# A change to a kernel

A Trainium2 kernel in raw Bass. Each change is traced through the code before it is run; then its result is given, and at the end why.

## The inputs

The reference program's inputs, by name, type and shape:

~~~text
x: float32 [32, 32, 256]
cond_2048: float32 [32, 256]
L0_cond_W_ih: float32 [256, 768]
L0_cond_W_hh: float32 [256, 768]
L0_cond_b_ih: float32 [768]
L0_cond_b_hh: float32 [768]
L0_attn_Wq: float32 [2048, 256]
L0_attn_Wk: float32 [2048, 256]
L0_attn_Wv: float32 [2048, 256]
L0_attn_Wo: float32 [256, 2048]
L0_attn_bo: float32 [256]
L0_cond2_b: float32 [256]
L0_ffn_router_w: float32 [8, 256]
L0_ffn_w1: float32 [8, 256, 128]
L0_ffn_w2: float32 [8, 256, 128]
L0_ffn_w3: float32 [8, 128, 256]
~~~

## The kernel

This version passes the check below. Parts that the changes do not touch are left out, as marked.

~~~python
from contextlib import ExitStack
import concourse.bass as bass
from concourse import mybir
F32 = mybir.dt.float32
F16 = mybir.dt.float16
U32 = mybir.dt.uint32
ALU = mybir.AluOpType
ACT = mybir.ActivationFunctionType
AX = mybir.AxisListType
P = 128
BATCH, STEPS, DIM = 32, 32, 256
TOKENS = BATCH * STEPS
KC = DIM // P
HEADS, HEAD_DIM = 32, 64
HALF = HEAD_DIM // 2
PER_GROUP = P // HALF
GROUPS = HEADS // PER_GROUP
CB = 4
CW = DIM // CB
TILE_B = P // STEPS
TILES = TOKENS // P
BH = BATCH // 2
TH = TOKENS // 2
TILES_H = TILES // 2
HP = PER_GROUP // 2
VW = PER_GROUP * HEAD_DIM
EXPERTS, FF = 8, 128
CH_GROUPS = DIM // CB
QUARTERS = 4
QB = BATCH // QUARTERS
QT = TOKENS // QUARTERS
QTILES = QT // P
TOTAL = QUARTERS * EXPERTS
HALF_FIRST = ((0, 0), (0, 1), (1, 0), (1, 1))
CHANNELS_FIRST = ((0, 0), (1, 0), (0, 1), (1, 1))
Y_PIECES = ((0, 0, BH), (0, BH, BATCH), (1, 0, QB), (1, QB, BH), (1, BH, BATCH))
Y_FIRST = 3
X2_LAST = 4 * (GROUPS - 1)
SPLIT = 256.0
STATE_SCALE = -2.0
QK_COLS = KC * 2 * DIM
V_COLS = KC * VW
WO_COLS = HP * DIM
W1_COLS = EXPERTS * KC * FF
W3_COLS = EXPERTS * DIM
RW_COLS = KC * EXPERTS
QK_AT = 0
QK1_AT = QK_AT + QK_COLS
V_AT = QK1_AT + QK_COLS
WO_AT = V_AT + V_COLS
WO_LAST_AT = QK1_AT
RW_AT = WO_AT + WO_COLS
# ... lines 53 to 55 left out
USED_COLS = W3_AT + W3_COLS
A_LOOPS = STEPS // 2
A_SPLIT, A_SPLIT_2, A_SPLIT_END = 3, 9, A_LOOPS - 2
SPLITS = A_SPLIT_END - A_SPLIT
SPLIT_STEP = -(-USED_COLS // SPLITS)
SPLIT_COLS = SPLIT_STEP * SPLITS
X_FIRST = 4
R, N, Z = range(3)
WARM = 20
KEEP_C = 4
ROT = 6
TAB_MASK = ROT * STEPS
TAB_IDENT = TAB_MASK + STEPS
TAB_IOTA = TAB_IDENT + P
TAB_COLS = TAB_IOTA + EXPERTS
def block_kernel(nc: bass.Bass, x_t, h0, w_ih, w_hh, gate_bias, w_first, w_qk, w_v, w_o, bo, tables, w_conv, conv_b, out):
    ctx = ExitStack()
    with ctx:
        def sb(name, shape, dt=F32):
            return ctx.enter_context(nc.sbuf_tensor(name, shape, dt))
        def pb(name, shape):
            return ctx.enter_context(nc.psum_tensor(name, shape, F32))
        def sem(name):
            return ctx.enter_context(nc.semaphore(name))
        ps_s = pb("ps_s", [P, 2, 512])
        ps_qk = pb("ps_qk", [P, 4, 512])
        ps_o = pb("ps_o", [P, 2, 512])
# ... lines 83 to 105 left out
        raw_o = sb("raw_o", [P, WO_COLS])
        tab = sb("tab", [P, TAB_COLS])
        bo_s = sb("bo_s", [P, KC])
        conv_bs = sb("conv_bs", [P, KC])
        k_bd = sb("k_bd", [P, 2, BATCH, PER_GROUP, STEPS])
        v_s = sb("v_s", [P, TILES, VW])
        soft = sb("soft", [P, 2, TILES_H * PER_GROUP, STEPS])
        stats = sb("stats", [P, 2, 3, TILES_H * PER_GROUP])
        turned = sb("turned", [P, 2, TILES_H * PER_GROUP, STEPS])
        p_bd = sb("p_bd", [P, 2, TILES_H * PER_GROUP, P])
        o_hi = sb("o_hi", [P, HP, TOKENS], F16)
        o_lo = sb("o_lo", [P, HP, TOKENS], F16)
        qk_cols = 2 * TOKENS
        q_s = arena[:, 0:qk_cols].rearrange("p (a b t) -> p a b t", a=2, b=BATCH)
        k_s = arena[:, qk_cols:2 * qk_cols].rearrange("p (a b t) -> p a b t", a=2, b=BATCH)
        prods = arena[:, 2 * qk_cols:4 * qk_cols].rearrange("p (u n c) -> p u n c", u=2, n=2)
        gru_room = turned[:, :, :, :].rearrange("p a r t -> p (a r t)")
        keptT, freshT = (gru_room[:, n * CW:(n + 1) * CW] for n in range(2))
        whh_half = soft[:, :, :, :].rearrange("p a r t -> p a (r t)")[:, :, 0:KC * CB * CW]
        def by_batch(a):
            return a.rearrange("p (k b) -> p k b", k=KC)
# ... lines 127 to 135 left out
        at = 3 * qk_cols
# ... lines 137 to 152 left out
        iota = tab[:, TAB_IOTA:TAB_IOTA + EXPERTS]
        def qk_w(w, at, pair, k):
            a = at + (k * 2 + pair) * DIM
            return w[:, a:a + DIM]
        def v_w(w, k):
            return w[:, V_AT + k * VW:V_AT + (k + 1) * VW]
        gate_r = ps_s[:, 0, 0:CW]
        bias_n = bias16[:, :].rearrange("p (a n c) -> p a n c", a=2, n=2)[:, :, 0, :]
        def bank_z(u):
            return ps_s[:, 1, :] if u == 0 else ps_qk[:, 3, :]
        def update(u):
            return bank_z(u)[:, CW:2 * CW]
        def gate_n(u):
            return ps_o[:, u, 0:2 * CW].rearrange("p (a c) -> p a c", a=2)
        def scores(half):
            return ps_s[:, half, :].rearrange("p (r t) -> p r t", t=STEPS)
        def sums(e):
            return ps_o[:, e % 4, :] if e % 4 < 2 else ps_qk[:, e % 4, :]
        def last_sums(q):
            return ps_qk[:, 3 - 2 * q, 0:DIM]
        def attended_in(g, half):
            return ps_s if isinstance(g, int) and (g, half) == (GROUPS - 1, 1) else ps_o
        def over(table, n):
            return table.rearrange("p (o t) -> p o t", o=1).broadcast_to([P, n, STEPS])
        h0_loaded = sem("h0_loaded")
        x_first_loaded = sem("x_first_loaded")
        wih_loaded = sem("wih_loaded")
        whh_loaded = [sem(f"whh_loaded{part}") for part in range(2)]
        none_kept = sem("none_kept")
        bias_loaded = sem("bias_loaded")
        x_loaded = sem("x_loaded")
        first_loaded = [sem(f"first_loaded{part}") for part in range(2)]
        consts_loaded = sem("consts_loaded")
        qk_loaded = sem("qk_loaded")
        v_loaded = sem("v_loaded")
        o_loaded = sem("o_loaded")
        warm_ready = sem("warm_ready")
        ones_ready = sem("ones_ready")
        bias_headed = sem("bias_headed")
        bias_ready = sem("bias_ready")
        k_diag_zeroed = sem("k_diag_zeroed")
        pool_set = sem("pool_set")
        x_ready = sem("x_ready")
        x_projected = sem("x_projected")
        reset_gates = sem("reset_gates")
        cand_gates = sem("cand_gates")
        update_gates = sem("update_gates")
        reset_ready = sem("reset_ready")
        update_ready = sem("update_ready")
        reset_done = sem("reset_done")
        cand_summed = sem("cand_summed")
# ... lines 204 to 227 left out
        scored = sem("scored")
        masked = sem("masked")
        max_ready = sem("max_ready")
        shifted = sem("shifted")
        exp_ready = sem("exp_ready")
        sum_ready = sem("sum_ready")
        rsum_ready = sem("rsum_ready")
        prob_ready = sem("prob_ready")
        prob_turned = sem("prob_turned")
        prob_spread = sem("prob_spread")
        attended = sem("attended")
        o_headed = sem("o_headed")
        o_split = sem("o_split")
        o_projected = sem("o_projected")
        conv_loaded = sem("conv_loaded")
        conv_w_headed = sem("conv_w_headed")
        conv_w_split = sem("conv_w_split")
        conv_bd_dve = sem("conv_bd_dve")
        conv_bd_pool = sem("conv_bd_pool")
# ... lines 247 to 275 left out
        def _(sp):
            sp.dma_start(bias_raw[:, :], gate_bias).then_inc(bias_loaded, 16)
            sp.dma_start(wih, w_ih).then_inc(wih_loaded, 16)
            sp.dma_start(whh[:, R], w_hh[:, R]).then_inc(whh_loaded[0], 16)
            sp.dma_start(whh[:, N:Z + 1], w_hh[:, N:Z + 1]).then_inc(whh_loaded[1], 16)
            sp.dma_start(xT[:, :, X_FIRST:STEPS, :], x_t[:, :, X_FIRST:STEPS, :]).then_inc(x_loaded, 16)
            sp.wait_ge(update_gates, 2)
            for part in range(2):
                cut = (A_SPLIT_2 - A_SPLIT) * SPLIT_STEP
                cols = slice(cut) if part == 0 else slice(cut, SPLIT_COLS)
                sp.dma_start(arena[:, cols], w_first[:, cols]).then_inc(first_loaded[part], 16)
            sp.dma_start(tab[:, :], tables).then_inc(consts_loaded, 16)
            sp.dma_start(conv_bs[:, :], conv_b).then_inc(consts_loaded, 16)
            sp.dma_start(bo_s[:, :], bo).then_inc(consts_loaded, 16)
            def load(raw, w, at, loaded):
                sp.dma_start(raw[:, :], w[bass.ds(at, 1)].rearrange("o p c -> p (o c)")).then_inc(loaded, 16)
            load(raw_qk, w_qk, 0, qk_loaded)
            load(raw_v, w_v, 0, v_loaded)
            load(raw_o, w_o, 0, o_loaded)
            sp.wait_ge(update_gates, STEPS)
            sp.dma_start(conv_raw, w_conv).then_inc(conv_loaded, 16)
            with sp.Fori(1, GROUPS - 2) as j:
                sp.wait_ge(qk_w_ready, j)
                load(raw_qk, w_qk, j, qk_loaded)
                sp.wait_ge(v_w_ready, j)
                load(raw_v, w_v, j, v_loaded)
                sp.wait_ge(o_w_ready, j + 1)
                load(raw_o, w_o, j, o_loaded)
            sp.wait_ge(v_w_ready, GROUPS - 2)
            load(raw_v, w_v, GROUPS - 2, v_loaded)
            sp.wait_ge(o_w_ready, GROUPS - 1)
            load(raw_o, w_o, GROUPS - 2, o_loaded)
            with sp.Fori(0, QUARTERS - 1) as n:
                sp.wait_ge(combined, n * EXPERTS + EXPERTS)
                sp.dma_start(out[bass.ds(n, 1)].rearrange("o q p c -> p (o q) c"), out_f[:, bass.ds(n * QTILES, QTILES), :])\
                    .then_inc(stored, 16)
            for q in range(QTILES):
                sp.wait_ge(tile_done, q + 1)
                sp.dma_start(out[QUARTERS - 1, q], out_f[:, (QUARTERS - 1) * QTILES + q, :]).then_inc(stored, 16)
            sp.wait_ge(stored, 16 * (QUARTERS - 1 + QTILES))
        @block.tensor
        def _(pe):
            def three(ps, a_hi, a_lo, b_hi, b_lo, first, last):
                pe.matmul(ps, a_lo, b_hi, start=first, stop=False)
                pe.matmul(ps, a_hi, b_lo, start=False, stop=False)
                return pe.matmul(ps, a_hi, b_hi, start=False, stop=last)
            def add_input(bank, cols, gate, u):
                for k in range(KC):
                    for c in range(CB):
                        mm = pe.matmul(bank[BATCH * c:BATCH * (c + 1), cols], x_now[:, u, k, :], wih[:, gate, k, c, :],
                                       start=False, stop=False, skip_group_check=True)
                return mm
            def add_state(bank, cols, rows, w, ks=range(KC), last=True):
                for k in ks:
                    for c in range(CB):
                        mm = pe.matmul(bank[BATCH * c:BATCH * (c + 1), cols], rows[:, k, :], w[:, k, c, :],
                                       start=False, stop=last and k == KC - 1, skip_group_check=True)
                return mm
            def gru_inputs(t, u):
                pe.wait_ge(reset_ready, t + 1)
                pe.matmul(gate_r, ones16[:, :], bias16[:, CW:2 * CW], start=True, stop=False, skip_group_check=True)
                pe.matmul(bank_z(u)[:, 0:CW], ones16[:, :], bias16[:, 3 * CW:4 * CW], start=True, stop=False, skip_group_check=True)
                pe.matmul(gate_n(u), ones16[:, :], bias_n, start=True, stop=False, skip_group_check=True)
                pe.wait_ge(x_ready, t + 1)
                add_input(ps_s[:, 0, :], slice(0, CW), R, u)
                add_input(bank_z(u), slice(0, CW), Z, u)
                add_input(ps_o[:, u, :], slice(0, CW), N, u).then_inc(x_projected, 1)
            def gru_state(t, u):
                half = whh_half.rearrange("p n (k c g) -> p n k c g", k=KC, c=CB)
                pe.wait_ge(kept_turned, t + 1)
                add_state(ps_s[:, 0, :], slice(0, CW), by_batch(keptT), half[:, 0], last=False)
                add_state(ps_o[:, u, :], slice(CW, 2 * CW), by_batch(keptT), half[:, 1], ks=range(1), last=False)
                pe.wait_ge(fresh_turned, t + 1)
                add_state(ps_s[:, 0, :], slice(0, CW), by_batch(freshT), whh[:, R]).then_inc(reset_gates, 1)
                add_state(ps_o[:, u, :], slice(CW, 2 * CW), by_batch(keptT), half[:, 1], ks=range(1, KC), last=False)
                add_state(ps_o[:, u, :], slice(CW, 2 * CW), by_batch(freshT), whh[:, N]).then_inc(cand_gates, 1)
                pe.wait_ge(state_ready, t + 1)
                add_state(bank_z(u), slice(0, CW), stateT[:, 1 - u], whh[:, Z]).then_inc(update_gates, 1)
            def project_part(pair, part, steps):
                cols = slice(part * P, part * P + P)
                for k in range(KC):
                    mm = three(ps_qk[:, 2 * pair + part, :].rearrange("p (b t) -> p b t", b=BH)[:, :, steps],
                               qk_w(w_hi, QK_AT, pair, k)[:, cols], qk_w(w_lo, QK_AT, pair, k)[:, cols],
                               hs_hi[:, k, 0:BH, steps], hs_lo[:, k, 0:BH, steps], k == 0, k == KC - 1)
                return mm
            def keep_clock(products, bank):
                for n in range(products):
                    pe.matmul(bank, warm[:, 0:P], warm[:, :], start=True, stop=True)
# ... lines 364 to 378 left out
            for part in range(2):
                mm = project_part(0, part, slice(STEPS - 2, STEPS))
            mm.then_inc(qk_projected, 1)
            pe.wait_ge(fresh_ready, STEPS + 1)
            for part in range(2):
                mm = project_part(1, part, slice(0, STEPS))
            mm.then_inc(qk_projected, 1)
            def project_qk(j, half, pairs=range(2)):
                at = QK1_AT if isinstance(j, int) and j == 1 else QK_AT
                for pair in pairs:
                    if half == 1 or (isinstance(j, int) and j == 1):
                        pe.wait_ge(qk_products, j * 4 + (2 * half + pair - 1))
                    for part in range(2):
                        for k in range(KC):
                            cols = slice(part * P, part * P + P)
                            mm = three(ps_qk[:, 2 * pair + part, :],
                                       qk_w(w_hi, at, pair, k)[:, cols], qk_w(w_lo, at, pair, k)[:, cols],
                                       hs_hi[:, k, half * BH:(half + 1) * BH, :], hs_lo[:, k, half * BH:(half + 1) * BH, :],
                                       k == 0, k == KC - 1)
                    mm.then_inc(qk_projected, 1)
            def project_v(j, pairs=range(TILES // 2)):
                for n in pairs:
                    if n >= 2:
                        pe.wait_ge(v_ready, j * 4 + (n - 1))
                    elif not (isinstance(j, int) and j == 0):
                        pe.wait_ge(o_split, j * 4 + (n - 1))
                    for h in range(2):
                        tile = 2 * n + h
                        seqs = slice(tile * TILE_B, (tile + 1) * TILE_B)
                        for k in range(KC):
                            mm = three(ps_o[:, n % 2, h * VW:(h + 1) * VW],
                                       hs_hi[:, k, seqs, :], hs_lo[:, k, seqs, :],
                                       v_w(w_hi, k), v_w(w_lo, k), k == 0, k == KC - 1)
                    mm.then_inc(v_projected, 1)
            def score(g, half):
                pe.wait_ge(k_spread, g * 2 + (half + 1))
                pe.wait_ge(qk_rotated, g * 4 + (2 * half + 2))
                for tile in range(TILES_H):
                    for part in range(2):
                        for b in range(TILE_B):
                            seq = half * BH + tile * TILE_B + b
                            mm = pe.matmul(ps_s[STEPS * b:STEPS * (b + 1), half, tile * P:(tile + 1) * P],
                                           q_s[:, part, seq, :], k_bd[:, part, seq, :, :],
                                           start=(part == 0), stop=(part == 1), skip_group_check=True)
                mm.then_inc(scored, 1)
            def attend(g, half):
                pe.wait_ge(prob_spread, g * 2 + (half + 1))
                if half == 0:
                    pe.wait_ge(v_ready, g * 4 + 4)
                for hp in range(HP):
                    if half == 1 and attended_in(g, half) is ps_o:
                        pe.wait_ge(o_split, g * 4 + (hp + 1))
                    for tile in range(TILES_H):
                        for e in range(2):
                            head = 2 * hp + e
                            mm = pe.matmul(attended_in(g, half)[HEAD_DIM * e:HEAD_DIM * (e + 1), hp, tile * P:(tile + 1) * P],
                                           v_s[:, half * TILES_H + tile, head * HEAD_DIM:(head + 1) * HEAD_DIM],
                                           p_bd[:, half, tile * PER_GROUP + head, :], start=True, stop=True,
                                           skip_group_check=True)
                    mm.then_inc(attended, 1)
            def project_o(g, order):
                pe.wait_ge(o_w_ready, g + 1)
                into, more = isinstance(g, int) and g == GROUPS - 1, isinstance(g, int) and g == GROUPS - 2
                for half, m in order:
                    if m == 0:
                        pe.wait_ge(o_split, g * 4 + (2 * half + 2))
                    for hp in range(HP):
                        at = (WO_LAST_AT if into else WO_AT) + hp * DIM + m * P
                        mm = three(ps_qk[:, 2 * m + half, :], w_hi[:, at:at + P], w_lo[:, at:at + P],
                                   o_hi[:, hp, half * TH:(half + 1) * TH], o_lo[:, hp, half * TH:(half + 1) * TH],
                                   hp == 0 and not into, hp == HP - 1 and not more)
                    mm.then_inc(o_projected, 1)
            def group(g):
                attend(g, 0)
                score(g + 1, 0)
                attend(g, 1)
                pe.wait_ge(qk_products, g * 4 + 8)
                project_o(g, HALF_FIRST)
                score(g + 1, 1)
                pe.wait_ge(qk_w_ready, g + 1)
                pe.wait_ge(x2_updated, g * 4 + 8)
                project_qk(g + 2, 0)
                pe.wait_ge(v_w_ready, g + 1)
                project_v(g + 1)
                project_qk(g + 2, 1)
# ... lines 464 to 489 left out
            def turn_residual(m, tiles):
                for tile in tiles:
                    a, b = divmod(tile % TILES_H * DIM + m * P, 512)
                    mm = pe.matmul((ps_s, ps_o)[tile // TILES_H][:, a, b:b + P], x2[:, m, tile * TILE_B:(tile + 1) * TILE_B, :],
                                   ident, start=True, stop=True)
                return mm
            def convolve(m):
                pe.wait_ge(x_split, 2 * (m + 1))
                for d in range(STEPS):
                    w = conv_bd[:, m * STEPS + d].rearrange("p c t n -> p (c t) n")
                    cols = slice(d * BATCH, (d + 1) * BATCH)
                    a, b = divmod(d * BATCH, 512)
                    mm = three(ps_qk[:, 2 * m + a, b:b + BATCH], w[:, :, 0], w[:, :, 1],
                               xc_hi[:, m, cols], xc_lo[:, m, cols], True, True)
                mm.then_inc(convolved, 1)
            def expand(n, e):
                for i, at in enumerate((W1_AT, W2_AT)):
                    for k in range(KC):
                        a = at + (e * KC + k) * FF
                        mm = three(ps_s[:, e % 2, i * QT:(i + 1) * QT], w_hi[:, a:a + FF], w_lo[:, a:a + FF],
                                   y_hi[:, k, bass.ds(n * QT, QT)], y_lo[:, k, bass.ds(n * QT, QT)], k == 0, k == KC - 1)
                mm.then_inc(expanded, 1)
            def contract(e):
                a = W3_AT + e * DIM
                for q in range(QTILES):
                    mm = three(sums(e)[:, q * DIM:(q + 1) * DIM],
                               hid_hi[:, e % 2, q * P:(q + 1) * P], hid_lo[:, e % 2, q * P:(q + 1) * P],
                               w_hi[:, a:a + DIM], w_lo[:, a:a + DIM], True, True)
                mm.then_inc(contracted, 1)
            def contract_last():
                a = W3_AT + (EXPERTS - 1) * DIM
                for q in range(QTILES):
                    three(last_sums(q), hid_hi[:, 1, q * P:(q + 1) * P], hid_lo[:, 1, q * P:(q + 1) * P],
                          w_hi[:, a:a + DIM], w_lo[:, a:a + DIM], True, True).then_inc(contracted, 1)
# ... lines 524 to 535 left out
            def route_tokens():
                pe.wait_ge(y_split, len(Y_PIECES))
                for tile in range(TILES):
                    for k in range(KC):
                        a = RW_AT + k * EXPERTS
                        mm = three(ps_qk[:, 0, tile * EXPERTS:(tile + 1) * EXPERTS],
                                   y_hi[:, k, tile * P:(tile + 1) * P], y_lo[:, k, tile * P:(tile + 1) * P],
                                   w_hi[:, a:a + EXPERTS], w_lo[:, a:a + EXPERTS], k == 0, k == KC - 1)
                mm.then_inc(routed, 1)
# ... lines 545 to 571 left out
        def _(act):
# ... lines 573 to 586 left out
            for n, (part, gate) in enumerate(((0, R), (1, N))):
                act.wait_ge(whh_loaded[part], 16)
                last = nc.scalar.activation(whh_half[:, n], whh[:, gate].rearrange("p k c g -> p (k c g)"), ACT.Copy, scale=0.5)
            last.then_inc(kept_turned, 1)
            act.wait_ge(hs_saved, 2)
            def gru_steps(i, split):
                for u in range(2):
# ... lines 594 to 603 left out
                    if split and u == 0:
                        cols = bass.ds((i - A_SPLIT) * SPLIT_STEP, SPLIT_STEP)
                        nc.scalar.activation(w_hi[:, cols], arena[:, cols], ACT.Copy, scale=SPLIT).then_inc(w_headed, 1)
                if split:
                    nc.scalar.activation(arena[:, cols], arena[:, cols], ACT.Copy, scale=SPLIT).then_inc(w_scaled, 1)
            gru_steps(0, False)
            act.wait_ge(x_loaded, 16)
# ... lines 611 to 620 left out
            act.wait_ge(state_ready, STEPS + 1)
            nc.scalar.copy(hs_hi[:, :, :, STEPS - 1], stateT[:, 1, :, :]).then_inc(last_headed, 1)
            act.wait_ge(consts_loaded, 48)
            for m in range(KC):
                nc.scalar.activation(x2[:, m, :, :], xT[:, m, 0:STEPS, :].rearrange("p t b -> p b t"), ACT.Identity,
                                     bias=bo_s[:, m:m + 1]).then_inc(x2_updated, 2)
            def spread_k(j, half, heads):
                act.wait_ge(qk_rotated, j * 4 + (2 * half + 1))
                for h in heads:
                    rows = slice(HALF * h, HALF * (h + 1))
                    last = nc.scalar.copy(k_bd[rows, :, half * BH:(half + 1) * BH, h, :],
                                          k_s[rows, :, half * BH:(half + 1) * BH, :])
                if h == PER_GROUP - 1:
                    last.then_inc(k_spread, 1)
            def exponent(g, half):
                act.wait_ge(shifted, g * 2 + (half + 1))
                nc.scalar.activation(scores(half), soft[:, half, :, :], ACT.Exp).then_inc(exp_ready, 1)
            def head_o(g, n):
                act.wait_ge(attended, g * 4 + (n + 1))
                half, hp = n // 2, n % 2
                nc.scalar.copy(o_hi[:, hp, half * TH:(half + 1) * TH], attended_in(g, half)[:, hp, :]).then_inc(o_headed, 1)
            def take_v(j, pairs=range(TILES // 2)):
                for n in pairs:
                    act.wait_ge(v_projected, j * 4 + (n + 1))
                    nc.scalar.copy(v_s[:, 2 * n:2 * n + 2, :], ps_o[:, n % 2, :]).then_inc(v_ready, 1)
            def spread_p(g, half, blocks=range(TILE_B)):
                act.wait_ge(prob_turned, g * 2 + (half + 1))
                for b in blocks:
                    part = slice(STEPS * b, STEPS * (b + 1))
                    last = nc.scalar.copy(p_bd[part, half, :, STEPS * b:STEPS * (b + 1)], turned[part, half, :, :])
                if b == TILE_B - 1:
                    last.then_inc(prob_spread, 1)
            early, late = range(PER_GROUP // 2), range(PER_GROUP // 2, PER_GROUP)
            def group(g):
                spread_k(g + 1, 1, early)
                head_o(g, 2)
                head_o(g, 3)
                exponent(g + 1, 0)
                spread_k(g + 1, 1, late)
                spread_p(g + 1, 0)
                exponent(g + 1, 1)
                for n in range(TILES // 2):
                    take_v(g + 1, range(n, n + 1))
                    spread_p(g + 1, 1, range(n, n + 1))
                spread_k(g + 2, 0, range(PER_GROUP))
                head_o(g + 1, 0)
                head_o(g + 1, 1)
            def last_groups(g):
                spread_k(g + 1, 1, early)
                spread_k(g + 1, 1, late)
                head_o(g, 2)
                head_o(g, 3)
                exponent(g + 1, 0)
                spread_p(g + 1, 0, range(1))
                take_v(g + 1, range(1))
                spread_p(g + 1, 0, range(1, 2))
                take_v(g + 1, range(1, 2))
                exponent(g + 1, 1)
                spread_p(g + 1, 0, range(2, TILE_B))
                take_v(g + 1, range(2, 4))
                spread_p(g + 1, 1)
                for n in range(4):
                    head_o(g + 1, n)
            act.wait_ge(k_diag_zeroed, 2)
            spread_k(0, 0, range(PER_GROUP))
            spread_k(0, 1, range(PER_GROUP))
            exponent(0, 0)
            spread_k(1, 0, early)
            take_v(0, range(2))
            act.wait_ge(pool_set, 1)
            spread_p(0, 0, range(TILE_B // 2))
            take_v(0, range(2, 3))
            exponent(0, 1)
            take_v(0, range(3, 4))
            spread_p(0, 0, range(TILE_B // 2, TILE_B))
            spread_k(1, 0, late)
            spread_p(0, 1)
            head_o(0, 0)
            head_o(0, 1)
            with act.Fori(0, GROUPS - 2) as g:
                group(g)
            last_groups(GROUPS - 2)
            nc.scalar.preload_act_table(ACT.Silu)
            def xc(part, m, half):
                return part[:, m, :].rearrange("p (c b) -> p c b", b=BATCH)[:, :, half * BH:(half + 1) * BH]
            for m in range(KC):
                for half in range(2):
                    act.wait_ge(x_turned, 2 * m + half + 1)
                    nc.scalar.copy(xc(xc_hi, m, half), x_turned_f[:, m, :, half * BH:(half + 1) * BH]).then_inc(x_headed, 1)
            def head_y(n):
                m, a, b = Y_PIECES[n]
                act.wait_ge(y_turned, n + 1)
                nc.scalar.activation(y_hi[:, m, a * STEPS:b * STEPS], y_turned_f[:, m, a:b, :].rearrange("p b t -> p (b t)"),
                                     ACT.Identity, bias=conv_bs[:, m:m + 1]).then_inc(y_headed, 1)
            def take_residual(half):
                act.wait_ge(residual_turned, half + 1)
                bank = (ps_s, ps_o)[half]
                nc.scalar.copy(out_f[:, half * TILES_H:(half + 1) * TILES_H, :].rearrange("p n c -> p (n c)"),
                               bank[:, :, :].rearrange("p a c -> p (a c)")).then_inc(residual_ready, 1)
            take_residual(0)
            for n in range(len(Y_PIECES)):
                head_y(n)
            def silu(n, e, first):
                act.wait_ge(expanded, n * EXPERTS + (e + 1))
                if not (first and e < 2):
                    act.wait_ge(hidden_ready, n * EXPERTS + (e - 1))
                nc.scalar.activation(gate_f[:, e % 2, :], ps_s[:, e % 2, 0:QT], ACT.Silu, scale=1.0 / SPLIT)\
                    .then_inc(silu_ready, 1)
            def head_hidden(n, e, first):
                act.wait_ge(hidden_ready, n * EXPERTS + (e + 1))
                if not (first and e < 2):
                    act.wait_ge(contracted, n * EXPERTS + (e - 1))
                nc.scalar.copy(hid_hi[:, e % 2, :], hid_f[:, e % 2, :]).then_inc(hidden_headed, 1)
            def quarter(n, first=False):
                for e in range(EXPERTS):
                    silu(n, e, first)
                    if first and e == 2:
                        act.wait_ge(margin_ready, 1)
                        nc.scalar.activation(route[:, :, 1:2], route[:, :, 0:1], ACT.Tanh, scale=0.5 / SPLIT)\
                            .then_inc(odds_ready, 1)
                    head_hidden(n, e, first)
                    if first and e == 0:
                        take_residual(1)
# ... lines 744 to 747 left out
        def _(dve):
# ... lines 749 to 751 left out
            for c in range(CB):
                rows = slice(BATCH * c, BATCH * (c + 1))
                nc.vector.memset(ones16[rows, rows], 1.0).then_inc(ones_ready, 1)
            nc.vector.memset(keptT, 0.0).then_inc(none_kept, 1)
            nc.vector.memset(fresh[:, :], 0.0).then_inc(fresh_ready, 1)
# ... lines 757 to 805 left out
            def wide(a, half):
                return stats[:, half, a, :].rearrange("p (r o) -> p r o", o=1).broadcast_to([P, rows, STEPS])
            def softmax_front(g, half):
                dve.wait_ge(scored, g * 2 + (half + 1))
                nc.vector.tensor_tensor(scores(half), scores(half), over(mask, rows), ALU.add).then_inc(masked, 1)
                dve.wait_ge(masked, g * 2 + (half + 1))
                nc.vector.tensor_reduce(stats[:, half, 0, :], scores(half), AX.X, ALU.max).then_inc(max_ready, 1)
                dve.wait_ge(max_ready, g * 2 + (half + 1))
                nc.vector.tensor_tensor(soft[:, half, :, :], scores(half), wide(0, half), ALU.subtract).then_inc(shifted, 1)
            def normalize(g, half):
                dve.wait_ge(exp_ready, g * 2 + (half + 1))
                nc.vector.tensor_reduce(stats[:, half, 1, :], scores(half), AX.X, ALU.add).then_inc(sum_ready, 1)
                dve.wait_ge(sum_ready, g * 2 + (half + 1))
                nc.vector.reciprocal(stats[:, half, 2, :], stats[:, half, 1, :]).then_inc(rsum_ready, 1)
                dve.wait_ge(rsum_ready, g * 2 + (half + 1))
                nc.vector.tensor_tensor(soft[:, half, :, :], scores(half), wide(2, half), ALU.mult)\
                    .then_inc(prob_ready, 1)
            def turn_probs(g, half):
                dve.wait_ge(prob_ready, g * 2 + (half + 1))
                nc.vector.transpose(turned[:, half, :, :], soft[:, half, :, :]).then_inc(prob_turned, 1)
            def softmax_back(g, half):
                normalize(g, half)
                turn_probs(g, half)
            def tail_o(g, n):
                half, hp = n // 2, n % 2
                dve.wait_ge(o_headed, g * 4 + (n + 1))
                cols = slice(half * TH, (half + 1) * TH)
                nc.vector.tensor_tensor(o_lo[:, hp, cols], attended_in(g, half)[:, hp, :], o_hi[:, hp, cols], ALU.subtract)\
                    .then_inc(o_split, 1)
            def add_o(g, n, order):
                half, m = order[n]
                dve.wait_ge(o_projected, g * 4 + (n + 1))
                part = x2[:, m, half * BH:(half + 1) * BH, :].rearrange("p b t -> p (b t)")
                nc.vector.scalar_tensor_tensor(part, ps_qk[:, 2 * m + half, :], 1.0 / (SPLIT * SPLIT * STATE_SCALE), part,
                                               ALU.mult, ALU.add).then_inc(x2_updated, 1)
            def spread_conv():
                dve.wait_ge(conv_w_split, 1)
                dve.wait_ge(scored, 2 * GROUPS)
                rows = slice(STEPS * (CB - 1), P)
                nc.vector.tensor_copy(conv_bd[rows, :, CB - 1], conv_w[rows, :, :, :]).then_inc(conv_bd_dve, 1)
            def group(g):
                softmax_front(g + 1, 0)
                tail_o(g, 2)
                tail_o(g, 3)
                normalize(g + 1, 0)
                dve.wait_ge(x2_updated, g * 4 + 4)
                for n in range(4):
                    add_o(g, n, HALF_FIRST)
                turn_probs(g + 1, 0)
                softmax_front(g + 1, 1)
                rotate(g + 2, 0, 0)
                softmax_back(g + 1, 1)
                rotate(g + 2, 0, 1)
                rotate(g + 2, 1, 0)
                rotate(g + 2, 1, 1)
                tail_o(g + 1, 0)
                tail_o(g + 1, 1)
            def last_groups(g):
                softmax_front(g + 1, 0)
                tail_o(g, 2)
                tail_o(g, 3)
                softmax_back(g + 1, 0)
                softmax_front(g + 1, 1)
                softmax_back(g + 1, 1)
                spread_conv()
                for n in range(4):
                    tail_o(g + 1, n)
# ... lines 873 to 893 left out
            def turn_x(m, half, updates):
                seqs = slice(half * BH, (half + 1) * BH)
                dve.wait_ge(x2_updated, X2_LAST + updates)
                nc.vector.transpose(x_turned_f[:, m, :, seqs].rearrange("p c b -> p b c"), x2[:, m, seqs, :]).then_inc(x_turned, 1)
            def tail_x(m, half):
                seqs = slice(half * BH, (half + 1) * BH)
                dve.wait_ge(x_headed, 2 * m + half + 1)
                nc.vector.tensor_tensor(xc_lo[:, m, :].rearrange("p (c b) -> p c b", b=BATCH)[:, :, seqs], x_turned_f[:, m, :, seqs],
                                        xc_hi[:, m, :].rearrange("p (c b) -> p c b", b=BATCH)[:, :, seqs], ALU.subtract)\
                    .then_inc(x_split, 1)
            def turn_y(n):
                m, a, b = Y_PIECES[n]
                dve.wait_ge(convolved, m + 1)
                nc.vector.transpose(y_turned_f[:, m, a:b, :],
                                    ps_qk[:, 2 * m:2 * m + 2, :].rearrange("p a (c b) -> p b (a c)", b=BATCH)[:, a:b, :])\
                    .then_inc(y_turned, 1)
            def tail_y(n):
                m, a, b = Y_PIECES[n]
                cols = slice(a * STEPS, b * STEPS)
                dve.wait_ge(y_headed, n + 1)
                nc.vector.scalar_tensor_tensor(y_lo[:, m, cols], y_turned_f[:, m, a:b, :].rearrange("p b t -> p (b t)"),
                                               conv_bs[:, m:m + 1], y_hi[:, m, cols], ALU.add, ALU.subtract).then_inc(y_split, 1)
# ... lines 916 to 938 left out
            def find_top():
                dve.wait_ge(routed, 1)
                nc.vector.tensor_copy(logits[:, :, :], ps_qk[:, 0, 0:TILES * EXPERTS].rearrange("p (q e) -> p q e", q=TILES))
                dve.drain()
                for q in range(TILES):
                    nc.vector.max(top[:, q, :], logits[:, q, :])
                dve.drain()
                nc.vector.tensor_tensor(route[:, :, 0:1], top[:, :, 0:1], top[:, :, 1:2], ALU.subtract)\
                    .then_inc(margin_ready, 1)
            def find_places():
                for q in range(TILES):
                    nc.vector.max_index(top_at[:, q, :], top[:, q, :], logits[:, q, :]).then_inc(top_found, 1)
                dve.wait_ge(top_found, TILES)
                nc.vector.tensor_copy(top_f[:, :, :], top_at[:, :, :]).then_inc(top_cast, 1)
            def share():
                dve.wait_ge(odds_ready, 1)
                nc.vector.tensor_scalar(route[:, :, 2:3], route[:, :, 1:2], 0.5 / SPLIT, 0.5 / SPLIT, ALU.mult, ALU.add)
                nc.vector.tensor_scalar(route[:, :, 3:4], route[:, :, 1:2], -0.5 / SPLIT, 0.5 / SPLIT, ALU.mult, ALU.add)\
                    .then_inc(shares_ready, 1)
            def choose():
                dve.wait_ge(top_cast, 1)
                def every_expert(a):
                    return a.rearrange("p q (s o) -> p q s o", o=1).broadcast_to([P, TILES, 2, EXPERTS])
# ... lines 962 to 972 left out
            def hidden(n, e, first):
                dve.wait_ge(silu_ready, n * EXPERTS + (e + 1))
                if not (first and e < 2):
                    dve.wait_ge(hidden_split, n * EXPERTS + (e - 1))
                nc.vector.scalar_tensor_tensor(hid_f[:, e % 2, :], ps_s[:, e % 2, QT:2 * QT], 1.0 / SPLIT,
                                               gate_f[:, e % 2, :], ALU.mult, ALU.mult).then_inc(hidden_ready, 1)
            def tail_hidden(n, e):
                dve.wait_ge(hidden_headed, n * EXPERTS + (e + 1))
                nc.vector.tensor_tensor(hid_lo[:, e % 2, :], hid_f[:, e % 2, :], hid_hi[:, e % 2, :], ALU.subtract)\
                    .then_inc(hidden_split, 1)
            def combine(n, e, contracted_by, first, tiles=range(QTILES)):
# ... lines 984 to 993 left out
                if QTILES - 1 in tiles:
                    last.then_inc(combined, 1)
            def first_quarter():
                hidden(0, 0, True)
# ... lines 998 to 1020 left out
            def quarter(n):
                for e in range(EXPERTS):
                    hidden(n, e, False)
                    at = (n, e - 2) if e >= 2 else (n - 1, EXPERTS + e - 2)
                    combine(*at, n * EXPERTS + (e - 1), False, range(1))
                    tail_hidden(n, e)
                    combine(*at, n * EXPERTS + (e - 1), False, range(1, QTILES))
# ... lines 1028 to 1033 left out
                tile = (QUARTERS - 1) * QTILES + q
                dve.wait_ge(contracted, TOTAL + q)
                nc.vector.scalar_tensor_tensor(out_f[:, tile, :], last_sums(q),
                                               pick[:, tile, 2, EXPERTS - 1:EXPERTS], out_f[:, tile, :],
                                               ALU.mult, ALU.add).then_inc(tile_done, 1)
        @block.gpsimd
        def _(pool):
            nc.gpsimd.memset(split_by[:, :], SPLIT).then_inc(hs_saved, 2)
            nc.gpsimd.memset(xT[:, :, STEPS:STEPS + 2, :], 0.0).then_inc(o_w_ready, 1)
            nc.gpsimd.memset(p_bd[:, :, :, :], 0.0).then_inc(pool_set, 1)
            for part in range(2):
                nc.gpsimd.memset(k_bd[:, part, :, :, :], 0.0).then_inc(k_diag_zeroed, 1)
            pool.wait_ge(k_diag_zeroed, 2)
            def split_state(t, u):
                now = bass.ds(t, 1)
                pool.wait_ge(state_ready, t + 2)
                hi = hs_hi[:, :, :, now].rearrange("p k b o -> p k (b o)")
                lo = hs_lo[:, :, :, now].rearrange("p k b o -> p k (b o)")
                nc.gpsimd.tensor_copy(hi, stateT[:, u, :, :]).then_inc(hs_hi_saved, 1)
                pool.wait_ge(hs_hi_saved, t + 1)
                nc.gpsimd.tensor_tensor(lo, stateT[:, u, :, :], hi, ALU.subtract).then_inc(hs_saved, 1)
            with pool.Fori(0, A_SPLIT + 1) as i:
                for u in range(2):
                    split_state(i * 2 + u, u)
            with pool.Fori(A_SPLIT + 1, A_SPLIT_END + 1) as i:
# ... lines 1059 to 1062 left out
                pool.wait_ge(w_scaled, i - A_SPLIT)
                nc.gpsimd.tensor_tensor(w_lo[:, cols], arena[:, cols], w_hi[:, cols], ALU.subtract).then_inc(w_split, 1)
            split_state(STEPS - 2, 0)
            def add_products(j, half, pair):
                n = 2 * half + pair
                pool.wait_ge(qk_products, j * 4 + (n + 1))
                into = (k_s, q_s)[pair][:, :, half * BH:(half + 1) * BH, :].rearrange("p a b t -> p a (b t)")
                both = prods[:, pair, :, :].rearrange("p n (a c) -> p n a c", a=2)
                nc.gpsimd.tensor_tensor(into, both[:, 0], both[:, 1], ALU.add).then_inc(qk_rotated, 1)
            def split_weights(raw, at, order, ready):
                cols = raw.shape[1]
                head, tail = w_hi[:, at:at + cols], w_lo[:, at:at + cols]
                by = split_by[:, 0:1].broadcast_to([P, cols])
                nc.gpsimd.tensor_tensor(head, raw[:, :], by, ALU.mult).then_inc(w_headed, 1)
                pool.wait_ge(w_headed, order)
                nc.gpsimd.tensor_tensor(raw[:, :], raw[:, :], by, ALU.mult).then_inc(w_scaled, 1)
                pool.wait_ge(w_scaled, order)
                nc.gpsimd.tensor_tensor(tail, raw[:, :], head, ALU.subtract).then_inc(ready, 1)
            def products(j, half):
                for pair in range(2):
                    add_products(j, half, pair)
            def split_qk(j, order):
                pool.wait_ge(qk_loaded, (j - 1) * 16)
                pool.wait_ge(qk_projected, 4 if isinstance(j, int) and j == 2 else j * 4)
                split_weights(raw_qk, QK_AT, order, qk_w_ready)
            def group(g, order, last=False):
                pool.wait_ge(v_loaded, g * 16 + 16)
                pool.wait_ge(v_projected, g * 4 + 4)
                split_weights(raw_v, V_AT, order + 1, v_w_ready)
                pool.wait_ge(o_loaded, g * 16 + 16)
                pool.wait_ge(o_projected, g * 4 + 4)
                split_weights(raw_o, WO_AT, order + 2, o_w_ready)
                if last:
                    pool.wait_ge(conv_loaded, 16)
                    pool.wait_ge(x2_updated, 4)
                    nc.gpsimd.tensor_copy(conv_w[:, :, :, 0], conv_raw).then_inc(conv_w_headed, 1)
                products(g + 2, 0)
                if last:
                    pool.wait_ge(conv_w_headed, 1)
                    nc.gpsimd.tensor_tensor(conv_w[:, :, :, 1], conv_raw, conv_w[:, :, :, 0], ALU.subtract).then_inc(conv_w_split, 1)
                products(g + 2, 1)
                if not last:
                    split_qk(g + 3, order + 3)
            def last_weights(g, order):
                pool.wait_ge(v_loaded, g * 16 + 16)
                pool.wait_ge(v_projected, g * 4 + 4)
                split_weights(raw_v, V_AT, order + 1, v_w_ready)
                pool.wait_ge(o_loaded, g * 16 + 16)
                split_weights(raw_o, WO_LAST_AT, order + 2, o_w_ready)
# ... lines 1112 to 1130 left out
def _tables(np):
# ... lines 1132 to 1135 left out
    for pair, scale in enumerate((1.0 / (SPLIT * STATE_SCALE), HEAD_DIM ** -0.5 / (SPLIT * STATE_SCALE))):
        for n, table in enumerate((cos, sin, -sin)):
            at = (3 * pair + n) * STEPS
            t[:, at:at + STEPS] = np.tile(table * np.float32(scale), (P // HALF, 1))
# ... lines 1140 to 1144 left out
def kernel(**inputs):
# ... lines 1146 to 1153 left out
    def state_rows(w):
        return w.reshape(CB, KC, 32, -1).transpose(0, 2, 1, 3).reshape(P, KC, -1)
# ... lines 1156 to 1163 left out
    for part in range(2):
# ... lines 1165 to 1169 left out
    def rotary_rows(w):
        return w.reshape(GROUPS, PER_GROUP, 2, HALF, DIM).transpose(0, 2, 1, 3, 4).reshape(GROUPS, DIM, DIM)
    def row_chunks(w):
        return con(np.stack([state_rows(m.T) for m in w]).reshape(GROUPS, P, -1))
# ... lines 1174 to 1176 left out
    def up(w):
        return w.reshape(EXPERTS, KC, P, FF).transpose(2, 0, 1, 3).reshape(P, W1_COLS)
# ... lines 1179 to 1194 left out
    args = [nc.dram_tensor(f"{n}_dram", v.shape, mybir.dt.from_np(v.dtype), kind="ExternalInput").ap()
            for n, v in arrays.items()]
    out = nc.dram_tensor("out_dram", (QUARTERS, QTILES, P, DIM), F32, kind="ExternalOutput").ap()
# ... lines 1198 to 1201 left out
~~~

## The check

Each version is built for the chip and then run in the instruction-level simulator with its race detector on. The run must end, and the outputs must be finite and agree with the reference within bounds. A version can fail by a data race, a semaphore race, a deadlock, NaN or inf, wrong values, a read of memory that it has not written, or a refusal by the build. The simulator fills memory that was never written with NaN and refuses most reads of bytes that still belong to an earlier tile.

## Change 1, to the kernel above

~~~diff
--- before.py
+++ after.py
@@ -112,7 +112,6 @@
         soft = sb("soft", [P, 2, TILES_H * PER_GROUP, STEPS])
         stats = sb("stats", [P, 2, 3, TILES_H * PER_GROUP])
         turned = sb("turned", [P, 2, TILES_H * PER_GROUP, STEPS])
-        p_bd = sb("p_bd", [P, 2, TILES_H * PER_GROUP, P])
         o_hi = sb("o_hi", [P, HP, TOKENS], F16)
         o_lo = sb("o_lo", [P, HP, TOKENS], F16)
         qk_cols = 2 * TOKENS
@@ -172,6 +171,11 @@
             return ps_qk[:, 3 - 2 * q, 0:DIM]
         def attended_in(g, half):
             return ps_s if isinstance(g, int) and (g, half) == (GROUPS - 1, 1) else ps_o
+        def attended_part(g, half, hp):
+            cols = slice(hp * TH // 2, (hp + 1) * TH // 2)
+            return attended_in(g, half)[:, :, cols].rearrange("p a (n q) -> p a n q", q=STEPS)
+        def part_o(o, half, hp):
+            return o[:, hp, half * TH:(half + 1) * TH].rearrange("p (n a q) -> p a n q", a=2, q=STEPS)
         def over(table, n):
             return table.rearrange("p (o t) -> p o t", o=1).broadcast_to([P, n, STEPS])
         h0_loaded = sem("h0_loaded")
@@ -191,7 +195,6 @@
         bias_headed = sem("bias_headed")
         bias_ready = sem("bias_ready")
         k_diag_zeroed = sem("k_diag_zeroed")
-        pool_set = sem("pool_set")
         x_ready = sem("x_ready")
         x_projected = sem("x_projected")
         reset_gates = sem("reset_gates")
@@ -234,7 +237,7 @@
         rsum_ready = sem("rsum_ready")
         prob_ready = sem("prob_ready")
         prob_turned = sem("prob_turned")
-        prob_spread = sem("prob_spread")
+        attended_first = sem("attended_first")
         attended = sem("attended")
         o_headed = sem("o_headed")
         o_split = sem("o_split")
@@ -401,7 +404,7 @@
                     if n >= 2:
                         pe.wait_ge(v_ready, j * 4 + (n - 1))
                     elif not (isinstance(j, int) and j == 0):
-                        pe.wait_ge(o_split, j * 4 + (n - 1))
+                        pe.wait_ge(o_split, j * 4)
                     for h in range(2):
                         tile = 2 * n + h
                         seqs = slice(tile * TILE_B, (tile + 1) * TILE_B)
@@ -422,20 +425,25 @@
                                            start=(part == 0), stop=(part == 1), skip_group_check=True)
                 mm.then_inc(scored, 1)
             def attend(g, half):
-                pe.wait_ge(prob_spread, g * 2 + (half + 1))
                 if half == 0:
                     pe.wait_ge(v_ready, g * 4 + 4)
-                for hp in range(HP):
-                    if half == 1 and attended_in(g, half) is ps_o:
-                        pe.wait_ge(o_split, g * 4 + (hp + 1))
+                elif attended_in(g, half) is ps_o:
+                    pe.wait_ge(o_split, g * 4 + 2)
+                pe.wait_ge(prob_turned, g * 2 + (half + 1))
+                for first in range(0, TILE_B, 2):
+                    if first > 0:
+                        pe.wait_ge(attended_first, g * 2 + (half + 1))
                     for tile in range(TILES_H):
-                        for e in range(2):
-                            head = 2 * hp + e
-                            mm = pe.matmul(attended_in(g, half)[HEAD_DIM * e:HEAD_DIM * (e + 1), hp, tile * P:(tile + 1) * P],
-                                           v_s[:, half * TILES_H + tile, head * HEAD_DIM:(head + 1) * HEAD_DIM],
-                                           p_bd[:, half, tile * PER_GROUP + head, :], start=True, stop=True,
-                                           skip_group_check=True)
-                    mm.then_inc(attended, 1)
+                        for head in range(PER_GROUP):
+                            hp, e = divmod(head, 2)
+                            for b in range(first, first + 2):
+                                rows = slice(STEPS * b, STEPS * (b + 1))
+                                at = (hp * TILES_H + tile) * 2 * STEPS + first // 2 * STEPS
+                                mm = pe.matmul(attended_in(g, half)[HEAD_DIM * e:HEAD_DIM * (e + 1), b % 2, at:at + STEPS],
+                                               v_s[rows, half * TILES_H + tile, head * HEAD_DIM:(head + 1) * HEAD_DIM],
+                                               turned[rows, half, tile * PER_GROUP + head, :], start=True, stop=True,
+                                               skip_group_check=True)
+                    mm.then_inc(*((attended, 2) if first > 0 else (attended_first, 1)))
             def project_o(g, order):
                 pe.wait_ge(o_w_ready, g + 1)
                 into, more = isinstance(g, int) and g == GROUPS - 1, isinstance(g, int) and g == GROUPS - 2
@@ -638,18 +646,11 @@
             def head_o(g, n):
                 act.wait_ge(attended, g * 4 + (n + 1))
                 half, hp = n // 2, n % 2
-                nc.scalar.copy(o_hi[:, hp, half * TH:(half + 1) * TH], attended_in(g, half)[:, hp, :]).then_inc(o_headed, 1)
+                nc.scalar.copy(part_o(o_hi, half, hp), attended_part(g, half, hp)).then_inc(o_headed, 1)
             def take_v(j, pairs=range(TILES // 2)):
                 for n in pairs:
                     act.wait_ge(v_projected, j * 4 + (n + 1))
                     nc.scalar.copy(v_s[:, 2 * n:2 * n + 2, :], ps_o[:, n % 2, :]).then_inc(v_ready, 1)
-            def spread_p(g, half, blocks=range(TILE_B)):
-                act.wait_ge(prob_turned, g * 2 + (half + 1))
-                for b in blocks:
-                    part = slice(STEPS * b, STEPS * (b + 1))
-                    last = nc.scalar.copy(p_bd[part, half, :, STEPS * b:STEPS * (b + 1)], turned[part, half, :, :])
-                if b == TILE_B - 1:
-                    last.then_inc(prob_spread, 1)
             early, late = range(PER_GROUP // 2), range(PER_GROUP // 2, PER_GROUP)
             def group(g):
                 spread_k(g + 1, 1, early)
@@ -657,11 +658,9 @@
                 head_o(g, 3)
                 exponent(g + 1, 0)
                 spread_k(g + 1, 1, late)
-                spread_p(g + 1, 0)
                 exponent(g + 1, 1)
                 for n in range(TILES // 2):
                     take_v(g + 1, range(n, n + 1))
-                    spread_p(g + 1, 1, range(n, n + 1))
                 spread_k(g + 2, 0, range(PER_GROUP))
                 head_o(g + 1, 0)
                 head_o(g + 1, 1)
@@ -671,14 +670,10 @@
                 head_o(g, 2)
                 head_o(g, 3)
                 exponent(g + 1, 0)
-                spread_p(g + 1, 0, range(1))
                 take_v(g + 1, range(1))
-                spread_p(g + 1, 0, range(1, 2))
                 take_v(g + 1, range(1, 2))
                 exponent(g + 1, 1)
-                spread_p(g + 1, 0, range(2, TILE_B))
                 take_v(g + 1, range(2, 4))
-                spread_p(g + 1, 1)
                 for n in range(4):
                     head_o(g + 1, n)
             act.wait_ge(k_diag_zeroed, 2)
@@ -687,14 +682,10 @@
             exponent(0, 0)
             spread_k(1, 0, early)
             take_v(0, range(2))
-            act.wait_ge(pool_set, 1)
-            spread_p(0, 0, range(TILE_B // 2))
             take_v(0, range(2, 3))
             exponent(0, 1)
             take_v(0, range(3, 4))
-            spread_p(0, 0, range(TILE_B // 2, TILE_B))
             spread_k(1, 0, late)
-            spread_p(0, 1)
             head_o(0, 0)
             head_o(0, 1)
             with act.Fori(0, GROUPS - 2) as g:
@@ -829,8 +820,7 @@
             def tail_o(g, n):
                 half, hp = n // 2, n % 2
                 dve.wait_ge(o_headed, g * 4 + (n + 1))
-                cols = slice(half * TH, (half + 1) * TH)
-                nc.vector.tensor_tensor(o_lo[:, hp, cols], attended_in(g, half)[:, hp, :], o_hi[:, hp, cols], ALU.subtract)\
+                nc.vector.tensor_tensor(part_o(o_lo, half, hp), attended_part(g, half, hp), part_o(o_hi, half, hp), ALU.subtract)\
                     .then_inc(o_split, 1)
             def add_o(g, n, order):
                 half, m = order[n]
@@ -1040,7 +1030,6 @@
         def _(pool):
             nc.gpsimd.memset(split_by[:, :], SPLIT).then_inc(hs_saved, 2)
             nc.gpsimd.memset(xT[:, :, STEPS:STEPS + 2, :], 0.0).then_inc(o_w_ready, 1)
-            nc.gpsimd.memset(p_bd[:, :, :, :], 0.0).then_inc(pool_set, 1)
             for part in range(2):
                 nc.gpsimd.memset(k_bd[:, part, :, :, :], 0.0).then_inc(k_diag_zeroed, 1)
             pool.wait_ge(k_diag_zeroed, 2)
~~~

### Trace

1. Hunks in order.
 - `p_bd` is removed.
 - `attended_part` and `part_o` are added, as views of the PSUM pair and of `o_hi`/`o_lo`.
 - `pool_set` is removed, and `prob_spread` gives way to `attended_first`.
 - `project_v` for n < 2 now waits `o_split >= j * 4`.
 - `attend` reads 32-row slices of `v_s` and `turned`. It writes bank `b % 2` at `at`, in two phases, and adds 2 to `attended` at the end.
 - `head_o` and `tail_o` use the new views.
 - All `spread_p` calls, the wait on `pool_set` and the `p_bd` memset go.

2. Constants: TILES = 8, TILES_H = 4, TH = 512, TILE_B = 4, PER_GROUP = 4, HP = 2, HEAD_DIM = 64, STEPS = 32, GROUPS = 8. Space only shrinks, by 2*16*128*4 = 16384 bytes per partition.

3. Are the operands of the new matmul legal? `v_s[rows, ..., 64 columns]` has 32 partitions starting at 0, 32, 64 or 96. `turned[rows, half, tile * PER_GROUP + head, :]` has the same rows and 32 columns. The output has 64 partitions at 0 or 64 and 32 fp32 columns. The largest `at` is (1*4+3)*64 + 32 = 480, and it ends at 512, within one bank. The 32-partition slices start at 0, 32, 64 or 96 and the 64-partition output at 0 or 64, so the operands are legal.

4. Can two row tiles write one bank together? The Trainium skill's PSUM page says that different row tiles writing the same bank at the same time collide. In phase first = 0, row tile 0 goes to bank 0 and row tile 32 to bank 1. In phase first = 2, row tile 64 goes to bank 0 and row tile 96 to bank 1. Between them stands `pe.wait_ge(attended_first, g * 2 + (half + 1))`. The last matmul of phase 0 raises it, and matmuls complete in program order. For g = 0 the values are 1 and 2, and for g = 7 they are 15 and 16, with one increment per attend. No overlap inside one attend.

5. What about full-array matmuls just before? For half 0, `v_ready >= g * 4 + 4` means ACT has copied out all four `project_v` outputs, which needs those matmuls complete. For half 1 in `ps_o`, `o_split >= g * 4 + 2` needs `o_headed`, which needs `attended`, so phase 2 of half 0 is complete and both banks are read out. For (7, 1) the target is `ps_s`: `prob_turned >= 16` follows `prob_ready`, hence the last reads of both score banks and the completion of `score(7, 1)`. These waits order the banks.

6. After attend(g, 0) comes `score(g + 1, 0)` in `ps_s`. After attend(g, 1) comes `project_o` in `ps_qk`. `project_v(g + 1)` next writes `ps_o` and waits `o_split >= (g + 1) * 4`, all four tails of g. That is needed because each hp part now covers both banks; the old j*4 - 1 for n = 0 would have left `tail_o(g, 3)` reading bank 0. The new count closes it.

7. Is `turned` overwritten while PE reads it? The old reader was ACT; now it is PE. In DVE `group(g)`, `tail_o(g, 2)` waits `o_headed >= 4g + 3`, and `head_o(g, 2)` waits `attended >= 4g + 3`. That value is reached only by the end of attend(g, 1), at 4g + 4. `turn_probs(g + 1, 0)` and `softmax_back(g + 1, 1)` come later in the code, so both halves of `turned` are free. `last_groups` has the same order. The prologue's rotation and softmax lines are partly left out.

8. Is `v_s` overwritten early? `take_v(g + 1)` waits `v_projected`, whose matmuls follow the `o_split` wait of step 6, so attend(g, 1) is complete.

9. Counts of `attended`: half 0 takes it from 4g to 4g + 2, satisfying `head_o(g, 0)` at 4g + 1 and `head_o(g, 1)` at 4g + 2. Half 1 brings 4g + 4. In group 7 the last wait is 32 and 8*4 = 32. attend(g, 1) waits on tails 0 and 1 of g, which need only half 0. `project_v(g + 1)` needs tails 2 and 3 of g, which come early in DVE's `group(g)` and in ACT's before `take_v`. No cycle appears.

10. Removed waits: the `pool_set` wait guarded only `p_bd`. The `k_bd` zeroing keeps `act.wait_ge(k_diag_zeroed, 2)`. `prob_turned` now gates PE directly. `exponent` still waits `shifted`.

11. Contents of each product: the contraction over 32 rows of block b gives sequence 4*tile + b only, with `start=True`. The block-diagonal zeros contributed nothing before, so the value of each 64x32 block is the same.

12. Where does each block lie? For hp, tile, b = first + a with f = first // 2, the bank is a and the column is hp*256 + (2*tile + f)*32 + q. With n = 2*tile + f, the block is at [a, n, q] inside the hp columns. Its token in the half is tile*128 + b*32 + q = (4*tile + 2f + a)*32 + q = (2n + a)*32 + q.

13. Does the copy-out keep that map? `attended_part` returns `"p a (n q) -> p a n q"`, dims [2, 8, 32], walking all of bank 0 first. `part_o` returns `"p (n a q) -> p n a q"`, dims [8, 2, 32], walking tokens in plain ascending order. The source walk is (a, n, q) and the destination walk is (n, a, q).
 - Source block 0 is a=0, n=0, token block 0, to destination block 0: right.
 - Source block 1 is a=0, n=1, token block 2, to destination block 1: wrong.
 - Source block 2 is token block 4, to destination block 2: wrong.
 - Source block 8 is a=1, n=0, token block 1, to destination block 8: wrong.
 - Source block 15 is token block 15: right.
 
 So 14 of 16 sequences per half and hp receive another sequence's attended values.

14. Could a later reader undo this? `tail_o` uses the same pair of views, so `o_lo` is permuted alike and hi + lo is consistent but misplaced. `project_o` reads `o_hi[:, hp, half * TH:(half + 1) * TH]` in plain order, and `add_o` adds to `x2[:, m, half * BH:(half + 1) * BH, :]` in plain sequence order. Nothing undoes it.

15. Would the build stop at the unequal dims [8, 2, 32] and [2, 8, 32]? Both hold 512 elements in three free dims. On ACT the printed `nc.scalar.copy(v_s[:, 2 * n:2 * n + 2, :], ps_o[:, n % 2, :])` already pairs [2, 256] with [512], so that engine's copy takes unequal dims of equal count. For `tensor_tensor` in `tail_o` no printed line shows such a pair, and the Trainium skill does not say. A refusal there stays possible.

16. Weighing: bank ordering, semaphore counts and reuse of `turned` hold. The fault met on every schedule is the dimension order of `part_o` against `attended_part`, which mixes sequences within each half. The data stay finite. The forecast is wrong values, with a refusal over the shapes of `tail_o` as the second possibility.

Verdict before the run: it gives wrong values (chance of passing: 6 in 100).

### Result

The version failed with a data race.

~~~text
PsumBankConflict: PSUM bank conflict (core 0): DVE READ(ps_o) and the earlier Activation READ(ps_o) both use PSUM bank 6, partitions 0-31, and nothing orders them: the earlier instruction is Activation instruction #182 and engine DVE is only synchronized with Activation instructions through #181.
Prior Instruction I-2299 : ACT TensorCopy wait:S[attended]>=2 out=[dt.float16@o_hi_set+1024:[[2048, 128], [32, 2], [64, 8], [1, 32]]] in=[dt.float32@ps_o_set+256:[[1024, 128], [512, 2], [1, 256]]]  update:S[o_headed]++1
Current Instruction I-2681 : DVE TensorTensor wait:S[o_headed]>=1 out=[dt.float16@o_lo_set:[[2048, 128], [32, 2], [64, 8], [1, 32]]] in=[dt.float32@ps_o_set:[[1024, 128], [512, 2], [1, 256]], dt.float16@o_hi_set:[[2048, 128], [32, 2], [64, 8], [1, 32]]] op=AluOpType.subtract  update:S[o_split]++1
~~~

## Trying a fix

The message sets ACT's `head_o(0, 1)`, which waits `attended >= 2` and reads from `ps_o` column 256, against DVE's `tail_o(0, 0)`, which waits `o_headed >= 1` and reads from column 0. Both patterns carry `[512, 2]`, so both read banks 0 and 1 of `ps_o`. The count 1 covers only `head_o(0, 0)`, ACT #181; #182 may still be reading. Formerly each `hp` had its own bank; `attended_part`, through its `[:, :, cols]`, set the fault off. Each first tail of a half, n = 0 or 2, therefore has to wait for both copies of its half: `o_headed >= g * 4 + 2 * half + 2`. The n = 2 tails share the slip, `ps_s` in group 7 included. The wait inside `tail_o` mends every call at once and keeps the two-bank layout.

~~~diff
--- before.py
+++ after.py
@@ -820,5 +820,5 @@
             def tail_o(g, n):
                 half, hp = n // 2, n % 2
-                dve.wait_ge(o_headed, g * 4 + (n + 1))
+                dve.wait_ge(o_headed, g * 4 + (2 * half + 2))
                 nc.vector.tensor_tensor(part_o(o_lo, half, hp), attended_part(g, half, hp), part_o(o_hi, half, hp), ALU.subtract)\
                     .then_inc(o_split, 1)
~~~

Both ACT copies of a half now end before either tail reads. ACT's next `ps_o` read, in `head_o(g, 2)`, `take_v` or, for group 7, `take_residual(1)`, follows matmuls that PE issues behind a wait for `o_split`, so the reverse order holds too. `head_o(g, 1)` and `head_o(g, 3)` need no tail of their own half, so no cycle appears. The message prints both views as 2 by 8 or merged 2 by 256, so the token map agrees. Left-out later waits remain the chief risk, a moderate one. Chance of passing: 88 in 100.

The patched version passed the check.

The passing run confirms that waiting for both ACT copies of a half closes the bank conflict, and shows wrong the trace's forecast of wrong values; the patched version was not run on a chip. The order is real, not a quieted check. It gives up the overlap of a half's second head copy with its first tail. Dividing the copies by bank in `attended_part` and `part_o` is another place to mend.

## Why change 1 failed

The deciding rule is on the Trainium skill's PSUM page: two engines may not be in one bank and quadrant together, reads against reads included, and disjoint columns do not help. The original `attended_in(g, half)[:, hp, :]` kept the tail and the next copy in different banks. The page reports ScalarE and VectorE reads that collide as an error with mostly wrong data, so on a chip the run could end in that error, with wrong values read, whenever the two reads meet in one bank and quadrant.

The trace in hindsight. Step 13 went wrong. It misquoted the pattern of `part_o` as `"p (n a q) -> p n a q"` with dims [8, 2, 32], where the code has `"p (n a q) -> p a n q"`. The result is [2, 8, 32], walked (a, n, q), exactly as `attended_part` is. Bank a, column block n goes to token block 2n + a, as step 12 requires. The 14 misplaced sequences do not exist. Step 14's permutation and step 15's unequal shapes fall with them, and so do the fault that step 16 names and its forecast of wrong values. The patched version leaves both views untouched and passes.

The real place was passed in step 6, which noted that "each hp part now covers both banks" but tested only `project_v` against it. Steps 4 to 6 checked PE against its neighbours, and no step tested ACT's second copy of a half against DVE's first tail. Step 16's claim that bank ordering holds was therefore false.

To carry over. When a change re-cuts how pieces lie across PSUM banks, list for each pair of engines the accesses that existing waits leave concurrent, reads included, and compare their banks and 32-partition quadrants rather than their columns. Read the dims of a `rearrange` from its right side, copied exactly from the code.
